# A change to a kernel

A Trainium2 kernel in Tile. Each change is traced through the code before it is run; then its result is given, and at the end why.

## The kernel

This version passes the check below.

~~~python
from contextlib import ExitStack
import concourse.bass as bass
import concourse.tile as tile
from concourse import mybir
from concourse.masks import make_identity
from concourse._compat import with_exitstack
F32 = mybir.dt.float32
AF = mybir.ActivationFunctionType
ALU = mybir.AluOpType
PSUM = bass.MemoryType.PSUM
P = 128
GC = 2
GT = GC * P
D = 512
KD = D // P
E = 1024
KE = E // P
FF = 2048
KF = FF // P
TAPS = 4
HIST = TAPS - 1
A_MIN = -200.0
A_SCALE = 2.0**-40
A_LOG_MAX = 88.0
class Mixer:
    def __init__(self, name, heads, state, c_at, mup_z, mup_conv, eps, norm_after_gate):
        self.name = name
        self.heads = heads
        self.head = E // heads
        self.state = state
        self.mup_z = mup_z
        self.mup_conv = mup_conv
        self.eps = eps
        self.norm_after_gate = norm_after_gate
        self.conv = E + 2 * state
        self.tiles = self.conv // P
        self.z0 = 0
        self.h0 = E
        self.bc0 = 2 * E
        self.dt0 = E + self.conv
        self.cols = self.dt0 + heads
        self.c_tile, self.c_part = c_at
MIX_A = Mixer("a", 16, 64, (KE, 64), 1.0, 1.0, 1e-6, True)
MIX_B = Mixer("b", 64, 128, (KE + 1, 0), 0.25, 0.5, 1e-5, False)
@with_exitstack
def hybrid_kernel(
    ctx: ExitStack,
    tc: tile.TileContext,
    x,
    a_in_w,
    a_conv_w,
    a_conv_b,
    a_dt_bias,
    a_A_log,
    a_D,
    a_norm_w,
    a_out_w,
    b_in_w,
    b_conv_w,
    b_conv_b,
    b_dt_bias,
    b_A_log,
    b_D,
    b_norm_w,
    b_out_w,
    in_gamma,
    in_beta,
    agg_w,
    agg_b,
    pn_gamma,
    pn_beta,
    d1_w,
    d1_b,
    d2_w,
    d2_b,
    bc_w,
    bc_b,
    gate_w,
    gate_b,
    out_gamma,
    out_beta,
    out,
):
    nc = tc.nc
    NB, S, _ = x.shape
    NCH = S // P
    NT = NB * NCH
    const = ctx.enter_context(tc.tile_pool(name="const", bufs=1))
    resid = ctx.enter_context(tc.tile_pool(name="resid", bufs=1))
    wts = ctx.enter_context(tc.tile_pool(name="wts", bufs=1))
    xt = [resid.tile([P, D], F32, tag=f"x{i}", name=f"x{i}") for i in range(NT)]
    x_rows = x.rearrange("b (c p) d -> (b c) p d", p=P)
    out_rows = out.rearrange("b (c p) d -> (b c) p d", p=P)
    def load_big(tag, shape, src, name, parts):
        t = wts.tile(shape, F32, tag=tag, name=name)
        v = src.rearrange("(k p) n -> p k n", p=P)
        for i, (k0, k1, n0, n1) in enumerate(parts):
            eng = nc.sync if i % 2 == 0 else nc.gpsimd
            eng.dma_start(t[:, k0:k1, n0:n1], v[:, k0:k1, n0:n1])
        return t
    nc.sync.dma_start(xt[0], x_rows[0])
    nc.gpsimd.dma_start(xt[1], x_rows[1])
    ident = const.tile([P, P], F32, tag="ident", name="ident")
    make_identity(nc, ident)
    ones = const.tile([P, P], F32, tag="ones", name="ones")
    nc.vector.memset(ones, 1.0)
    le = const.tile([P, P], F32, tag="le", name="le")
    nc.gpsimd.affine_select(
        out=le, in_=ones, compare_op=ALU.is_ge, fill=0.0, base=0, pattern=[[1, P]], channel_multiplier=-1
    )
    gt = const.tile([P, P], F32, tag="gt", name="gt")
    nc.gpsimd.affine_select(
        out=gt, in_=ones, compare_op=ALU.is_gt, fill=0.0, base=0, pattern=[[-1, P]], channel_multiplier=1
    )
    neg_half = const.tile([P, 1], F32, tag="neg_half", name="neg_half")
    nc.vector.memset(neg_half, -0.5)
    def rsqrt(v):
        nc.gpsimd.tensor_tensor(v, v, neg_half[: v.shape[0]], ALU.pow)
    def layer_stats(pool, src, eps, tag, name):
        n = src.shape[0]
        st = pool.tile([P, 6], F32, tag=f"st_{tag}", name=f"st_{name}")
        nc.vector.bn_stats(st[:n], src)
        mv = pool.tile([P, 2], F32, tag=f"mv_{tag}", name=f"mv_{name}")
        nc.vector.bn_aggr(mv[:n], st[:n])
        nc.vector.tensor_scalar_add(mv[:n, 1:2], mv[:n, 1:2], eps)
        rsqrt(mv[:n, 1:2])
        return mv[:n]
    def normalize(dst, src, mv):
        nc.vector.tensor_scalar(dst, src, mv[:, 0:1], mv[:, 1:2], ALU.subtract, ALU.mult)
    def mixer(m, in_w, conv_w, conv_b, dt_bias, A_log, Dv, norm_w, out_w, first):
        NH, HD, N = m.heads, m.head, m.state
        HB = 4
        HT = P // HD
        HALF = NH // 2
        CT = max(HD, 32)
        CG = P // CT
        HC = CT // HD
        HW = 2 * HC - 1
        stack = ExitStack()
        with stack:
            wk = stack.enter_context(tc.tile_pool(name=f"wk_{m.name}", bufs=1, reuse_waits="tile"))
            sm = stack.enter_context(tc.tile_pool(name=f"sm_{m.name}", bufs=2, reuse_waits="tile"))
            p_mm = stack.enter_context(tc.tile_pool(name=f"mm_{m.name}", bufs=3, space=PSUM))
            p_seg = stack.enter_context(tc.tile_pool(name=f"seg_{m.name}", bufs=2, space=PSUM))
            p_tp = stack.enter_context(tc.tile_pool(name=f"tp_{m.name}", bufs=1, space=PSUM))
            p_y = stack.enter_context(tc.tile_pool(name=f"y_{m.name}", bufs=2, space=PSUM))
            def mm(name):
                return p_mm.tile([P, 512], F32, tag="mm", name=name)
            cuts = [(m.bc0, m.cols), (m.h0, m.h0 + 512), (m.h0 + 512, m.bc0), (m.z0, 512), (512, m.h0)]
            w_in = load_big(
                "w1", [P, KD, m.cols], in_w, f"w_in_{m.name}", [(0, KD, n0, n1) for n0, n1 in cuts]
            )
            cw = wk.tile([P, m.tiles, TAPS], F32, tag="cw", name=f"cw_{m.name}")
            nc.sync.dma_start(cw, conv_w)
            cb = wk.tile([P, m.tiles], F32, tag="cb", name=f"cb_{m.name}")
            nc.sync.dma_start(cb, conv_b)
            nw = wk.tile([P, KE], F32, tag="nw", name=f"nw_{m.name}")
            nc.sync.dma_start(nw, norm_w)
            dtb = wk.tile([P, NH], F32, tag="dtb", name=f"dtb_{m.name}")
            nc.sync.dma_start(dtb, dt_bias.partition_broadcast(P))
            Ab = wk.tile([P, NH], F32, tag="Ab", name=f"Ab_{m.name}")
            nc.sync.dma_start(Ab, A_log.partition_broadcast(P))
            Dc = wk.tile([P, KE], F32, tag="Dc", name=f"Dc_{m.name}")
            d_heads = Dv.rearrange("(e h) -> h e", h=HT)
            for h in range(HT):
                nc.sync.dma_start(
                    Dc[h * HD : (h + 1) * HD, :], d_heads[h : h + 1, :].to_broadcast([HD, KE])
                )
            if first:
                for i in range(2, NT):
                    (nc.sync if i % 2 == 0 else nc.gpsimd).dma_start(xt[i], x_rows[i])
            w_out = load_big("w2", [P, KE, D], out_w, f"w_out_{m.name}", [(0, KE, 0, D)])
            nc.vector.tensor_scalar_mul(cw, cw, 0.5 * m.mup_conv)
            nc.vector.tensor_scalar_mul(cb, cb, 0.5)
            nc.vector.tensor_scalar_min(Ab, Ab, A_LOG_MAX)
            nc.scalar.activation(Ab, Ab, AF.Exp)
            nc.vector.tensor_scalar_mul(Ab, Ab, -A_SCALE)
            for e in range(KE):
                nc.vector.tensor_scalar_mul(w_out[:, e, :], w_out[:, e, :], nw[:, e : e + 1])
            hdts = [
                wk.tile([P, NH // HC, HW, HD], F32, tag=f"hdt{i}", name=f"hdt_{m.name}_{i}") for i in range(2)
            ]
            if HC > 1:
                for t in hdts:
                    nc.gpsimd.memset(t, 0.0)
            def front(b, g, prev_xnT):
                tag = f"{m.name}_{b}_{g}"
                xnT = wk.tile([P, KD, HIST + GT], F32, tag="xnT", name=f"xnT_{tag}", bufs=2)
                if g == 0:
                    nc.gpsimd.memset(xnT[:, :, 0:HIST], 0.0)
                else:
                    nc.gpsimd.tensor_copy(xnT[:, :, 0:HIST], prev_xnT[:, :, GT : GT + HIST])
                for c in range(GC):
                    i = b * NCH + g * GC + c
                    mv = layer_stats(sm, xt[i], 1e-5, "x", f"{tag}_{c}")
                    xn = wk.tile([P, D], F32, tag="xn", name=f"xn_{tag}_{c}")
                    normalize(xn, xt[i], mv)
                    tp = p_tp.tile([P, 512], F32, tag="tp", name=f"tpx_{tag}_{c}")
                    for k in range(KD):
                        nc.tensor.transpose(tp[:, k * P : (k + 1) * P], xn[:, k * P : (k + 1) * P], ident)
                    nc.scalar.copy(
                        xnT[:, :, HIST + c * P : HIST + (c + 1) * P], tp.rearrange("p (k t) -> p k t", k=KD)
                    )
                v = sm.tile([P, GC, NH], F32, tag="v", name=f"v_{tag}", bufs=1)
                for c in range(GC):
                    pd = mm(f"pd_{tag}_{c}")
                    for k in range(KD):
                        nc.tensor.matmul(
                            pd[:, :NH],
                            xnT[:, k, HIST + c * P : HIST + (c + 1) * P],
                            w_in[:, k, m.dt0 : m.dt0 + NH],
                            start=(k == 0),
                            stop=(k == KD - 1),
                        )
                    nc.vector.tensor_add(v[:, c, :], pd[:, :NH], dtb)
                dt = sm.tile([P, GC, NH], F32, tag="dt", name=f"dt_{tag}")
                nc.vector.tensor_scalar_max(dt, v, 0.0)
                nc.vector.scalar_tensor_tensor(v, dt, -2.0, v, ALU.mult, ALU.add)
                ex = sm.tile([P, GC, NH], F32, tag="ex", name=f"ex_{tag}", bufs=1)
                nc.scalar.activation(ex, v, AF.Exp)
                u1 = sm.tile([P, GC, NH], F32, tag="u1", name=f"u1_{tag}", bufs=1)
                nc.vector.tensor_scalar_add(u1, ex, 1.0)
                nc.scalar.activation(v, u1, AF.Ln)
                nc.vector.tensor_add(dt, dt, v)
                nc.vector.tensor_scalar_add(v, u1, -1.0)
                nc.vector.tensor_sub(ex, ex, v)
                nc.vector.reciprocal(u1, u1)
                nc.vector.tensor_mul(ex, ex, u1)
                nc.vector.tensor_add(dt, dt, ex)
                a = sm.tile([P, GC, NH], F32, tag="a", name=f"a_{tag}")
                nc.vector.tensor_mul(a, dt, Ab.unsqueeze(1).to_broadcast([P, GC, NH]))
                nc.vector.tensor_scalar(a, a, A_MIN * A_SCALE, 1.0 / A_SCALE, ALU.max, ALU.mult)
                Bc = wk.tile([N, GT], F32, tag="Bc", name=f"Bc_{tag}", bufs=2)
                Cc = wk.tile([N, GT], F32, tag="Cc", name=f"Cc_{tag}", bufs=2)
                hs = []
                for j in [*range(KE, m.tiles), *range(KE)]:
                    ps = mm(f"pc_{tag}_{j}")
                    for k in range(KD):
                        nc.tensor.matmul(
                            ps[:, : HIST + GT],
                            w_in[:, k, m.h0 + j * P : m.h0 + (j + 1) * P],
                            xnT[:, k, :],
                            start=(k == 0),
                            stop=(k == KD - 1),
                        )
                    u = wk.tile([P, GT], F32, tag="u", name=f"u_{tag}_{j}", bufs=2)
                    nc.scalar.activation(
                        u, ps[:, 0:GT], AF.Identity, bias=cb[:, j : j + 1], scale=cw[:, j, 0:1]
                    )
                    for k in range(1, TAPS):
                        nc.vector.scalar_tensor_tensor(
                            u, ps[:, k : k + GT], cw[:, j, k : k + 1], u, ALU.mult, ALU.add
                        )
                    th = wk.tile([P, GT], F32, tag="th", name=f"th_{tag}_{j}", bufs=2)
                    nc.scalar.activation(th, u, AF.Tanh)
                    if j >= KE:
                        if j == KE:
                            nc.vector.scalar_tensor_tensor(Bc, th[:N], 1.0, u[:N], ALU.add, ALU.mult)
                        if j == m.c_tile:
                            q = slice(m.c_part, m.c_part + N)
                            nc.vector.scalar_tensor_tensor(Cc, th[q], 1.0, u[q], ALU.add, ALU.mult)
                        continue
                    if j % 2 == 0:
                        hs.append(wk.tile([P, 2, GT], F32, tag="h", name=f"h_{tag}_{j}", bufs=7))
                    nc.vector.scalar_tensor_tensor(hs[-1][:, j % 2, :], th, 1.0, u, ALU.add, ALU.mult)
                return xnT, dt, a, Bc, Cc, hs
            gc = 0.5 * m.mup_z
            def gates(b, g, xnT):
                zs = []
                for r in range(KE // 2):
                    tag = f"{m.name}_{b}_{g}_{r}"
                    pz = mm(f"pz_{tag}")
                    for q in range(2):
                        e = 2 * r + q
                        for k in range(KD):
                            nc.tensor.matmul(
                                pz[:, q * GT : (q + 1) * GT],
                                w_in[:, k, m.z0 + e * P : m.z0 + (e + 1) * P],
                                xnT[:, k, HIST:],
                                start=(k == 0),
                                stop=(k == KD - 1),
                            )
                    tz = wk.tile([P, 512], F32, tag="t2k", name=f"tz_{tag}", bufs=4)
                    nc.scalar.activation(tz, pz, AF.Tanh, scale=gc)
                    z = wk.tile([P, 2, GT], F32, tag="z", name=f"z_{tag}", bufs=4)
                    nc.vector.scalar_tensor_tensor(z.rearrange("p e t -> p (e t)"), tz, 1.0, pz, ALU.add, ALU.mult)
                    zs.append(z)
                return zs
            def heads_of(ap):
                return ap.rearrange("p (h d) -> p h d", d=HD)
            def over_head(ap, parts, n):
                return ap.unsqueeze(2).to_broadcast([parts, n, HD])
            def packed(t, n):
                return t[:, n, 0::2, :]
            def chunk(b, g, c, fr, zs, Sp):
                xnT, dt, a, Bc, Cc, hs = fr
                ci = g * GC + c
                i = b * NCH + ci
                tag = f"{m.name}_{i}"
                cols = slice(c * P, (c + 1) * P)
                begin, end = ci == 0, ci == NCH - 1
                hdt = hdts[i % 2]
                for half in range(2):
                    tp = p_tp.tile([P, 512], F32, tag="tp", name=f"tph_{tag}_{half}")
                    for q in range(4):
                        nc.tensor.transpose(tp[:, q * P : (q + 1) * P], hs[half * 2 + q // 2][:, q % 2, cols], ident)
                    n = slice(half * HALF // HC, (half + 1) * HALF // HC)
                    nc.vector.tensor_mul(
                        packed(hdt, n),
                        tp.rearrange("p (n u d) -> p n u d", u=HC, d=HD),
                        dt[:, c, half * HALF : (half + 1) * HALF]
                        .rearrange("p (n u) -> p n u", u=HC)
                        .unsqueeze(3)
                        .to_broadcast([P, HALF // HC, HC, HD]),
                    )
                    for r in range(2 * half, 2 * half + 2):
                        nc.gpsimd.tensor_mul(
                            hs[r][:, :, cols],
                            hs[r][:, :, cols],
                            Dc[:, 2 * r : 2 * r + 2].unsqueeze(2).to_broadcast([P, 2, P]),
                        )
                pg = mm(f"pg_{tag}")
                nc.tensor.matmul(pg[:, :P], Bc[:, cols], Cc[:, cols], start=True, stop=True)
                Gm = wk.tile([P, P], F32, tag="Gm", name=f"Gm_{tag}", bufs=2)
                nc.vector.tensor_mul(Gm, pg[:, :P], le)
                if not begin:
                    pe = mm(f"pe_{tag}")
                    nc.tensor.matmul(pe[:, :NH], le, a[:, c, :], start=True, stop=True)
                    el = sm.tile([P, NH], F32, tag="el", name=f"el_{tag}", bufs=1)
                    nc.scalar.activation(el, pe[:, :NH], AF.Exp)
                if not end:
                    pr = mm(f"pr_{tag}")
                    nc.tensor.matmul(pr[:, :NH], gt, a[:, c, :], start=True, stop=True)
                    er = sm.tile([P, NH], F32, tag="er", name=f"er_{tag}", bufs=1)
                    nc.scalar.activation(er, pr[:, :NH], AF.Exp)
                if not begin and not end:
                    pt = mm(f"pt_{tag}")
                    nc.tensor.matmul(pt[:N, :NH], ones[:, :N], a[:, c, :], start=True, stop=True)
                    et = sm.tile([P, NH], F32, tag="et", name=f"et_{tag}", bufs=1)
                    nc.scalar.activation(et[:N], pt[:N, :NH], AF.Exp)
                sqs = []
                yf = wk.tile([P, KE, P], F32, tag="yf", name=f"yf_{tag}")
                for half in range(2):
                    hsl = slice(half * 512, (half + 1) * 512)
                    py = p_y.tile([P, 4, P], F32, tag="y", name=f"py_{tag}_{half}")
                    if not begin:
                        po = mm(f"po_{tag}_{half}")
                        nc.tensor.matmul(po, Cc[:, cols], Sp[:, hsl], start=True, stop=True)
                        tmp = wk.tile([P, 512], F32, tag="t2k", name=f"yo_{tag}_{half}", bufs=4)
                        nc.vector.tensor_mul(
                            heads_of(tmp),
                            heads_of(po),
                            over_head(el[:, half * HALF : (half + 1) * HALF], P, HALF),
                        )
                        for q in range(4):
                            nc.tensor.matmul(
                                py[:, q, :],
                                tmp[:, q * P : (q + 1) * P],
                                ident,
                                start=(q == 0),
                                stop=False,
                                skip_group_check=True,
                            )
                    started = [not begin] * CG
                    sets = [
                        [(e * HT + cg * HC + u, e, cg, u) for e in es for cg in range(CG)]
                        for es in ([(e,) for e in range(4 * half, 4 * half + 4)] if CG == 4 else [(4 * half, 4 * half + 1), (4 * half + 2, 4 * half + 3)])
                        for u in range(HC)
                    ]
                    for s, heads in enumerate(sets):
                        h0, step = heads[0][0], heads[1][0] - heads[0][0]
                        am = wk.tile([P, HB, P], F32, tag="am", name=f"am_{tag}_{half}_{s}", bufs=2)
                        nc.vector.tensor_mul(
                            am,
                            le.unsqueeze(1).to_broadcast([P, HB, P]),
                            a[:, c, h0 : h0 + (HB - 1) * step + 1 : step].unsqueeze(2).to_broadcast([P, HB, P]),
                        )
                        sg_ps = p_seg.tile([P, HB * P], F32, tag="seg", name=f"seg_{tag}_{half}_{s}")
                        nc.tensor.matmul(
                            sg_ps, gt, am.rearrange("p h l -> p (h l)"), start=True, stop=True
                        )
                        L = wk.tile([P, HB, P], F32, tag="L", name=f"L_{tag}_{half}_{s}", bufs=3)
                        nc.scalar.activation(L.rearrange("p h l -> p (h l)"), sg_ps, AF.Exp)
                        nc.vector.tensor_mul(L, L, Gm.unsqueeze(1).to_broadcast([P, HB, P]))
                        for hq, (h, e, cg, u) in enumerate(heads):
                            nc.tensor.matmul(
                                py[cg * CT : (cg + 1) * CT, e % 4, :],
                                hdt[:, h // HC, u : u + HC, :],
                                L[:, hq, :],
                                start=not started[cg],
                                stop=False,
                                skip_group_check=True,
                            )
                            started[cg] = True
                    yh = yf[:, half * 4 : (half + 1) * 4, :]
                    sq = wk.tile([P, 4, P], F32, tag="t2k", name=f"sq_{tag}_{half}", bufs=4)
                    for r in range(2):
                        nc.vector.tensor_add(
                            yh[:, 2 * r : 2 * r + 2, :], py[:, 2 * r : 2 * r + 2, :], hs[half * 2 + r][:, :, cols]
                        )
                    if not m.norm_after_gate:
                        nc.scalar.activation(sq, yh, AF.Square)
                    for r in range(2):
                        nc.gpsimd.tensor_mul(
                            yh[:, 2 * r : 2 * r + 2, :], yh[:, 2 * r : 2 * r + 2, :], zs[half * 2 + r][:, :, cols]
                        )
                    if m.norm_after_gate:
                        nc.scalar.activation(sq, yh, AF.Square, scale=gc)
                    sqs.append(sq)
                if not end:
                    hdr = wk.tile([P, E], F32, tag="hdr", name=f"hdr_{tag}")
                    nc.gpsimd.tensor_mul(
                        hdr.rearrange("p (n u d) -> p n u d", u=HC, d=HD),
                        packed(hdt, slice(0, NH // HC)),
                        er.rearrange("p (n u) -> p n u", u=HC).unsqueeze(3).to_broadcast([P, NH // HC, HC, HD]),
                    )
                    tp = p_tp.tile([P, 512], F32, tag="tp", name=f"tpb_{tag}")
                    nc.tensor.transpose(tp[:, :N], Bc[:, cols], ident[:N, :N])
                    Bt = wk.tile([P, N], F32, tag="Bt", name=f"Bt_{tag}")
                    nc.scalar.copy(Bt, tp[:, :N])
                    if begin:
                        Sp = wk.tile([N, E], F32, tag="S", name=f"S_{tag}")
                    else:
                        nc.gpsimd.tensor_mul(heads_of(Sp), heads_of(Sp), over_head(et[:N], N, NH))
                    for half in range(2):
                        hsl = slice(half * 512, (half + 1) * 512)
                        pst = mm(f"pst_{tag}_{half}")
                        nc.tensor.matmul(pst[:N, :], Bt, hdr[:, hsl], start=True, stop=True)
                        if begin:
                            nc.vector.tensor_copy(Sp[:, hsl], pst[:N, :])
                        else:
                            nc.vector.tensor_add(Sp[:, hsl], Sp[:, hsl], pst[:N, :])
                ssq = mm(f"ssq_{tag}")
                for e in range(KE):
                    nc.tensor.matmul(
                        ssq[:, 0:1], sqs[e // 4][:, e % 4, :], ones[:, 0:1], start=(e == 0), stop=(e == KE - 1)
                    )
                rs = sm.tile([P, 1], F32, tag="rs", name=f"rs_{tag}", bufs=1)
                nc.vector.tensor_scalar(rs, ssq[:, 0:1], 1.0 / E, m.eps, ALU.mult, ALU.add)
                rsqrt(rs)
                nc.vector.tensor_scalar_mul(rs, rs, gc)
                pout = mm(f"pout_{tag}")
                for e in range(KE):
                    nc.tensor.matmul(
                        pout, yf[:, e, :], w_out[:, e, :], start=(e == 0), stop=(e == KE - 1)
                    )
                nc.vector.scalar_tensor_tensor(xt[i], pout, rs, xt[i], ALU.mult, ALU.add)
                return Sp
            groups = [(b, g) for b in range(NB) for g in range(NCH // GC)]
            fr, Sp = front(0, 0, None), None
            for n, (b, g) in enumerate(groups):
                ahead = None
                if n + 1 < len(groups):
                    ahead = front(*groups[n + 1], fr[0])
                zs = gates(b, g, fr[0])
                for c in range(GC):
                    Sp = chunk(b, g, c, fr, zs, Sp)
                fr = ahead
    def ffn(r, last):
        stack = ExitStack()
        with stack:
            wk = stack.enter_context(tc.tile_pool(name=f"wk_f{r}", bufs=1, reuse_waits="tile"))
            sm = stack.enter_context(tc.tile_pool(name=f"sm_f{r}", bufs=4, reuse_waits="tile"))
            p_tp = stack.enter_context(tc.tile_pool(name=f"tp_f{r}", bufs=3, space=PSUM))
            p_g = stack.enter_context(tc.tile_pool(name=f"g_f{r}", bufs=3, space=PSUM))
            p_t = stack.enter_context(tc.tile_pool(name=f"t_f{r}", bufs=2, space=PSUM))
            def row(src, tag, parts=P):
                t = wk.tile([parts, D], F32, tag=tag, name=f"{tag}_{r}")
                nc.gpsimd.dma_start(t, src.partition_broadcast(parts))
                return t
            def col(src, tag, n):
                t = wk.tile([P, n], F32, tag=tag, name=f"{tag}_{r}")
                nc.sync.dma_start(t, src)
                return t
            gw = wk.tile([P, KD, D], F32, tag="gw", name=f"gw_{r}")
            nc.gpsimd.dma_start(gw, gate_w.rearrange("(k p) n -> p k n", p=P))
            gb = row(gate_b, "gb")
            ing, inb = col(in_gamma, "ing", KD), col(in_beta, "inb", KD)
            agb, d2b = row(agg_b, "agb", NB), row(d2_b, "d2b", NB)
            png, pnb = col(pn_gamma, "png", KD), col(pn_beta, "pnb", KD)
            d1b = col(d1_b, "d1b", KF)
            w_agg = wk.tile([P, KD, D], F32, tag="aggbc", name=f"agg_{r}")
            nc.sync.dma_start(w_agg, agg_w.rearrange("(k p) n -> p k n", p=P))
            w_d1 = load_big("w1", [P, KD, FF], d1_w, f"d1_{r}", [(0, KD, q * D, (q + 1) * D) for q in range(FF // D)])
            d2_rows = d2_w.rearrange("(s r) n -> s r n", s=2)
            w_d2 = [load_big("w2", [P, KF // 2, D], d2_rows[0], f"d2a_{r}", [(0, KE, 0, D)])]
            t = wk.tile([P, KF // 2, D], F32, tag="d2b_w", name=f"d2b_w_{r}")
            nc.gpsimd.dma_start(t, d2_rows[1].rearrange("(k p) n -> p k n", p=P))
            w_d2.append(t)
            gam, bet, bcb = row(out_gamma, "gam"), row(out_beta, "bet"), row(bc_b, "bcb")
            def spread(ap):
                return ap.unsqueeze(2).to_broadcast([P, ap.shape[1], NB])
            def to_columns(src, n, name):
                tp = p_tp.tile([P, 512], F32, tag="tp", name=name)
                for k in range(n):
                    nc.tensor.transpose(
                        tp[:, k * NB : (k + 1) * NB], src[:, k * P : (k + 1) * P], ident[:NB, :NB]
                    )
                return tp[:, : n * NB].rearrange("p (k b) -> p k b", k=n)
            def project(src, weight, n, name):
                ps = p_t.tile([P, D], F32, tag="t", name=name)
                for k in range(n):
                    nc.tensor.matmul(ps[:NB], src[:, k, :], weight(k), start=(k == 0), stop=(k == n - 1))
                return ps[:NB]
            xl = wk.tile([NB, D], F32, tag="row", name=f"xl_{r}")
            for b in range(NB):
                nc.sync.dma_start(xl[b : b + 1, :], xt[b * NCH + NCH - 1][P - 1 : P, :])
            for n, eps in enumerate((1e-5, 1e-6)):
                normalize(xl, xl, layer_stats(sm, xl, eps, "l", f"l{n}_{r}"))
            xlT = wk.tile([P, KD, NB], F32, tag="xlT", name=f"xlT_{r}")
            nc.vector.tensor_mul(xlT, to_columns(xl, KD, f"tpl_{r}"), spread(ing))
            nc.vector.tensor_add(xlT, xlT, spread(inb))
            th = wk.tile([NB, D], F32, tag="thought", name=f"thought_{r}")
            nc.vector.tensor_add(th, project(xlT, lambda k: w_agg[:, k, :], KD, f"agg_ps_{r}"), agb)
            for s in range(4):
                tag = f"{r}_{s}"
                tn = wk.tile([NB, D], F32, tag="row", name=f"tn_{tag}")
                normalize(tn, th, layer_stats(sm, th, 1e-6, "l", f"t{tag}"))
                tnT = sm.tile([P, KD, NB], F32, tag="tnT", name=f"tnT_{tag}")
                nc.vector.tensor_mul(tnT, to_columns(tn, KD, f"tpt_{tag}"), spread(png))
                nc.vector.tensor_add(tnT, tnT, spread(pnb))
                hT = sm.tile([P, KF, NB], F32, tag="hT", name=f"hT_{tag}")
                for q in range(FF // D):
                    ps = project(tnT, lambda k: w_d1[:, k, q * D : (q + 1) * D], KD, f"d1_ps_{tag}_{q}")
                    hr = sm.tile([NB, D], F32, tag="hr", name=f"hr_{tag}_{q}", bufs=2)
                    nc.scalar.copy(hr, ps)
                    blocks = slice(q * KD, (q + 1) * KD)
                    nc.vector.tensor_add(
                        hT[:, blocks, :], to_columns(hr, KD, f"tph_{tag}_{q}"), spread(d1b[:, blocks])
                    )
                nc.scalar.activation(hT, hT, AF.Gelu)
                ps = project(hT, lambda k: w_d2[k // KE][:, k % KE, :], KF, f"d2_ps_{tag}")
                nc.vector.tensor_add(th, th, d2b)
                nc.vector.tensor_add(th, th, ps)
            w_bc = wk.tile([P, KD, D], F32, tag="aggbc", name=f"bc_{r}")
            nc.sync.dma_start(w_bc, bc_w.rearrange("(k p) n -> p k n", p=P))
            nc.vector.tensor_scalar_mul(bcb, bcb, 0.5)
            thT = wk.tile([P, KD, NB], F32, tag="xlT", name=f"thT_{r}")
            nc.vector.tensor_copy(thT, to_columns(th, KD, f"tpth_{r}"))
            hbc = []
            for b in range(NB):
                rep = wk.tile([P, KD, P], F32, tag="xnT", name=f"rep_{r}_{b}", bufs=3)
                nc.vector.tensor_copy(rep, thT[:, :, b : b + 1].to_broadcast([P, KD, P]))
                ps = p_g.tile([P, 512], F32, tag="g", name=f"bc_ps_{r}_{b}")
                for k in range(KD):
                    nc.tensor.matmul(ps, rep[:, k, :], w_bc[:, k, :], start=(k == 0), stop=(k == KD - 1))
                t = wk.tile([P, D], F32, tag=f"hbc{b}", name=f"hbc_{r}_{b}")
                nc.vector.scalar_tensor_tensor(t, ps, 0.5, bcb, ALU.mult, ALU.add)
                hbc.append(t)
            for i in range(NT):
                tag = f"{r}_{i}"
                mv = layer_stats(sm, xt[i], 1e-5, "g", f"g{tag}")
                xn = wk.tile([P, D], F32, tag="xn", name=f"xn_f{tag}", bufs=5)
                normalize(xn, xt[i], mv)
                tp = p_tp.tile([P, 512], F32, tag="tp", name=f"tpg_{tag}")
                for k in range(KD):
                    nc.tensor.transpose(tp[:, k * P : (k + 1) * P], xn[:, k * P : (k + 1) * P], ident)
                xnT = wk.tile([P, KD, P], F32, tag="xnT", name=f"xnT_f{tag}", bufs=3)
                nc.scalar.copy(xnT.rearrange("p k t -> p (k t)"), tp)
                ps = p_g.tile([P, 512], F32, tag="g", name=f"g_ps_{tag}")
                for k in range(KD):
                    nc.tensor.matmul(ps, xnT[:, k, :], gw[:, k, :], start=(k == 0), stop=(k == KD - 1))
                sg = wk.tile([P, D], F32, tag="sg", name=f"sg_{tag}", bufs=5)
                nc.vector.tensor_add(sg, ps, gb)
                nc.scalar.activation(sg, sg, AF.Tanh, scale=0.5)
                nc.vector.scalar_tensor_tensor(sg, sg, 1.0, hbc[i // NCH], ALU.add, ALU.mult)
                nc.gpsimd.tensor_add(xn, xn, sg)
                mv = layer_stats(sm, xn, 1e-6, "o", f"o{tag}")
                normalize(xn, xn, mv)
                nc.gpsimd.tensor_mul(xn, xn, gam)
                nc.gpsimd.tensor_add(xn, xn, bet)
                nc.vector.tensor_add(xt[i], xt[i], xn)
                if last:
                    nc.sync.dma_start(out_rows[i], xt[i])
    mixer(MIX_A, a_in_w, a_conv_w, a_conv_b, a_dt_bias, a_A_log, a_D, a_norm_w, a_out_w, True)
    ffn(0, False)
    mixer(MIX_B, b_in_w, b_conv_w, b_conv_b, b_dt_bias, b_A_log, b_D, b_norm_w, b_out_w, False)
    ffn(1, True)
def _columns(v):
    return v.reshape(-1, P).T
def _taps(w):
    return w.reshape(-1, P, TAPS).transpose(1, 0, 2)
_A, _B, _F = "L0_attn_a_", "L0_attn_b_", "L0_ffn_"
_INS = [
    (_A + "x", None),
    (_A + "in_proj_w", lambda w: w.T),
    (_A + "conv_w", _taps),
    (_A + "conv_b", _columns),
    (_A + "dt_bias", None),
    (_A + "A_log", None),
    (_A + "D", None),
    (_A + "norm_w", _columns),
    (_A + "out_proj_w", lambda w: w.T),
    (_B + "in_proj_w", None),
    (_B + "conv_w", _taps),
    (_B + "conv_b", _columns),
    (_B + "dt_bias", None),
    (_B + "A_log", None),
    (_B + "D", None),
    (_B + "norm_w", _columns),
    (_B + "out_proj_w", None),
    (_F + "in_gamma", _columns),
    (_F + "in_beta", _columns),
    (_F + "agg_w", None),
    (_F + "agg_b", None),
    (_F + "pn_gamma", _columns),
    (_F + "pn_beta", _columns),
    (_F + "d1_w", None),
    (_F + "d1_b", _columns),
    (_F + "d2_w", None),
    (_F + "d2_b", None),
    (_F + "bc_w", None),
    (_F + "bc_b", None),
    (_F + "gate_w", None),
    (_F + "gate_b", None),
    (_F + "out_gamma", None),
    (_F + "out_beta", None),
]
def kernel(**inputs):
    import numpy as _np
    import concourse.bacc as _bacc
    from concourse.bass_utils import run_bass_kernel_spmd as _run
    nc = _bacc.Bacc("TRN2", target_bir_lowering=False, num_devices=1)
    arrays, args = {}, []
    for name, lay in _INS:
        a = _np.asarray(inputs[name])
        a = _np.ascontiguousarray(lay(a) if lay else a)
        arrays[f"in_{name}"] = a
        args.append(nc.dram_tensor(f"in_{name}", a.shape, mybir.dt.from_np(a.dtype), kind="ExternalInput").ap())
    shape = inputs[_A + "x"].shape
    args.append(nc.dram_tensor("out_0", shape, F32, kind="ExternalOutput").ap())
    with tile.TileContext(nc) as tc:
        hybrid_kernel(tc, *args)
    r = _run(nc, [arrays], core_ids=[0])
    return r.results[0]["out_0"]
~~~

## The check

Each version is built for the chip and then run in the instruction-level simulator with its race detector on. The run must end, and the outputs must be finite and agree with the reference within bounds. A version can fail by a data race, a semaphore race, a deadlock, NaN or inf, wrong values, a read of memory that it has not written, or a refusal by the build. The simulator fills memory that was never written with NaN and refuses most reads of bytes that still belong to an earlier tile. Tile gives a tile its slot at its first write; tiles of one tag take their slots in the order in which the code first writes them, while other ready work may be reordered; a deadlock over slots is found when the kernel is built.

## Change 1, to the kernel above

~~~diff
--- before.py
+++ after.py
@@ -22,6 +22,7 @@
 A_MIN = -200.0
 A_SCALE = 2.0**-40
 A_LOG_MAX = 88.0
+A_ROUND = 1.5 * 2.0**17
 class Mixer:
     def __init__(self, name, heads, state, c_at, mup_z, mup_conv, eps, norm_after_gate):
         self.name = name
@@ -136,14 +137,16 @@
         CG = P // CT
         HC = CT // HD
         HW = 2 * HC - 1
+        TS = NH // 16
+        HP = max(NH, 32)
         stack = ExitStack()
         with stack:
             wk = stack.enter_context(tc.tile_pool(name=f"wk_{m.name}", bufs=1, reuse_waits="tile"))
             sm = stack.enter_context(tc.tile_pool(name=f"sm_{m.name}", bufs=2, reuse_waits="tile"))
             p_mm = stack.enter_context(tc.tile_pool(name=f"mm_{m.name}", bufs=3, space=PSUM))
             p_seg = stack.enter_context(tc.tile_pool(name=f"seg_{m.name}", bufs=2, space=PSUM))
-            p_tp = stack.enter_context(tc.tile_pool(name=f"tp_{m.name}", bufs=1, space=PSUM))
-            p_y = stack.enter_context(tc.tile_pool(name=f"y_{m.name}", bufs=2, space=PSUM))
+            p_y = stack.enter_context(tc.tile_pool(name=f"y_{m.name}", bufs=1, space=PSUM))
+            dram = stack.enter_context(tc.tile_pool(name=f"cs_{m.name}", bufs=2, space=bass.MemoryType.DRAM))
             def mm(name):
                 return p_mm.tile([P, 512], F32, tag="mm", name=name)
             cuts = [(m.bc0, m.cols), (m.h0, m.h0 + 512), (m.h0 + 512, m.bc0), (m.z0, 512), (512, m.h0)]
@@ -183,6 +186,25 @@
             if HC > 1:
                 for t in hdts:
                     nc.gpsimd.memset(t, 0.0)
+            eye = ident.rearrange("p (r w) -> p r w", w=32)
+            pick = wk.tile([P, TS], F32, tag="pick", name=f"pick_{m.name}")
+            for t in range(TS):
+                nc.vector.tensor_reduce(
+                    pick[:, t : t + 1], eye[:, :, 2 * t : 2 * t + 2], mybir.AxisListType.XY, ALU.add
+                )
+            heads4 = wk.tile([P, HB], F32, tag="heads4", name=f"heads4_{m.name}")
+            for h in range(HB):
+                nc.vector.tensor_reduce(
+                    heads4[:, h : h + 1], eye[:, :, 8 + h : 13 + h : 4], mybir.AxisListType.XY, ALU.add
+                )
+            pasts, sums = [], []
+            for i in range(2):
+                past = wk.tile([P, TS, P], F32, tag=f"past{i}", name=f"past_{m.name}_{i}")
+                nc.vector.tensor_scalar_mul(past, pick.unsqueeze(2).to_broadcast([P, TS, P]), -1.0)
+                upto = wk.tile([P, HB, P], F32, tag=f"upto{i}", name=f"upto_{m.name}_{i}")
+                nc.vector.tensor_copy(upto, heads4.unsqueeze(2).to_broadcast([P, HB, P]))
+                pasts.append(past)
+                sums.append(upto)
             def front(b, g, prev_xnT):
                 tag = f"{m.name}_{b}_{g}"
                 xnT = wk.tile([P, KD, HIST + GT], F32, tag="xnT", name=f"xnT_{tag}", bufs=2)
@@ -195,7 +217,7 @@
                     mv = layer_stats(sm, xt[i], 1e-5, "x", f"{tag}_{c}")
                     xn = wk.tile([P, D], F32, tag="xn", name=f"xn_{tag}_{c}")
                     normalize(xn, xt[i], mv)
-                    tp = p_tp.tile([P, 512], F32, tag="tp", name=f"tpx_{tag}_{c}")
+                    tp = mm(f"tpx_{tag}_{c}")
                     for k in range(KD):
                         nc.tensor.transpose(tp[:, k * P : (k + 1) * P], xn[:, k * P : (k + 1) * P], ident)
                     nc.scalar.copy(
@@ -218,7 +240,8 @@
                 nc.vector.scalar_tensor_tensor(v, dt, -2.0, v, ALU.mult, ALU.add)
                 ex = sm.tile([P, GC, NH], F32, tag="ex", name=f"ex_{tag}", bufs=1)
                 nc.scalar.activation(ex, v, AF.Exp)
-                u1 = sm.tile([P, GC, NH], F32, tag="u1", name=f"u1_{tag}", bufs=1)
+                u1 = wk.tile([P, 512], F32, tag="t2k", name=f"u1_{tag}", bufs=3)
+                u1 = u1[:, : GC * NH].rearrange("p (c h) -> p c h", c=GC)
                 nc.vector.tensor_scalar_add(u1, ex, 1.0)
                 nc.scalar.activation(v, u1, AF.Ln)
                 nc.vector.tensor_add(dt, dt, v)
@@ -230,6 +253,30 @@
                 a = sm.tile([P, GC, NH], F32, tag="a", name=f"a_{tag}")
                 nc.vector.tensor_mul(a, dt, Ab.unsqueeze(1).to_broadcast([P, GC, NH]))
                 nc.vector.tensor_scalar(a, a, A_MIN * A_SCALE, 1.0 / A_SCALE, ALU.max, ALU.mult)
+                parts = wk.tile([P, 512], F32, tag="t2k", name=f"parts_{tag}", bufs=3)
+                parts = parts[:, : GC * 2 * HP].rearrange("p (c i h) -> p c i h", c=GC, i=2)
+                if HP > NH:
+                    nc.gpsimd.memset(parts, 0.0)
+                hi, lo = parts[:, :, 0, :NH], parts[:, :, 1, :NH]
+                nc.vector.tensor_scalar(hi, a, A_ROUND, A_ROUND, ALU.add, ALU.subtract)
+                nc.vector.tensor_sub(lo, a, hi)
+                pcs = mm(f"pcs_{tag}")
+                for c in range(GC):
+                    nc.tensor.matmul(
+                        pcs[: 2 * HP, c * P : (c + 1) * P],
+                        parts[:, c, :, :].rearrange("p i h -> p (i h)"),
+                        le,
+                        start=True,
+                        stop=True,
+                    )
+                ncs = wk.tile([P, 512], F32, tag="t2k", name=f"ncs_{tag}", bufs=3)
+                ncs = ncs[:, :GT].rearrange("p (c l) -> p c l", c=GC)
+                nc.scalar.mul(
+                    ncs[: 2 * HP], pcs[: 2 * HP, :GT].rearrange("p (c l) -> p c l", c=GC), -1.0
+                )
+                cs = dram.tile([2, NH, GC, P], F32, tag="cs", name=f"csd_{tag}")
+                for i in range(2):
+                    nc.sync.dma_start(cs[i], ncs[i * HP : i * HP + NH])
                 Bc = wk.tile([N, GT], F32, tag="Bc", name=f"Bc_{tag}", bufs=2)
                 Cc = wk.tile([N, GT], F32, tag="Cc", name=f"Cc_{tag}", bufs=2)
                 hs = []
@@ -263,7 +310,7 @@
                     if j % 2 == 0:
                         hs.append(wk.tile([P, 2, GT], F32, tag="h", name=f"h_{tag}_{j}", bufs=7))
                     nc.vector.scalar_tensor_tensor(hs[-1][:, j % 2, :], th, 1.0, u, ALU.add, ALU.mult)
-                return xnT, dt, a, Bc, Cc, hs
+                return xnT, dt, a, cs, Bc, Cc, hs
             gc = 0.5 * m.mup_z
             def gates(b, g, xnT):
                 zs = []
@@ -280,7 +327,7 @@
                                 start=(k == 0),
                                 stop=(k == KD - 1),
                             )
-                    tz = wk.tile([P, 512], F32, tag="t2k", name=f"tz_{tag}", bufs=4)
+                    tz = wk.tile([P, 512], F32, tag="t2k", name=f"tz_{tag}", bufs=3)
                     nc.scalar.activation(tz, pz, AF.Tanh, scale=gc)
                     z = wk.tile([P, 2, GT], F32, tag="z", name=f"z_{tag}", bufs=4)
                     nc.vector.scalar_tensor_tensor(z.rearrange("p e t -> p (e t)"), tz, 1.0, pz, ALU.add, ALU.mult)
@@ -293,7 +340,7 @@
             def packed(t, n):
                 return t[:, n, 0::2, :]
             def chunk(b, g, c, fr, zs, Sp):
-                xnT, dt, a, Bc, Cc, hs = fr
+                xnT, dt, a, cs, Bc, Cc, hs = fr
                 ci = g * GC + c
                 i = b * NCH + ci
                 tag = f"{m.name}_{i}"
@@ -301,7 +348,7 @@
                 begin, end = ci == 0, ci == NCH - 1
                 hdt = hdts[i % 2]
                 for half in range(2):
-                    tp = p_tp.tile([P, 512], F32, tag="tp", name=f"tph_{tag}_{half}")
+                    tp = mm(f"tph_{tag}_{half}")
                     for q in range(4):
                         nc.tensor.transpose(tp[:, q * P : (q + 1) * P], hs[half * 2 + q // 2][:, q % 2, cols], ident)
                     n = slice(half * HALF // HC, (half + 1) * HALF // HC)
@@ -319,6 +366,16 @@
                             hs[r][:, :, cols],
                             Dc[:, 2 * r : 2 * r + 2].unsqueeze(2).to_broadcast([P, 2, P]),
                         )
+                past, upto = pasts[i % 2], sums[i % 2]
+                for r in range(4):
+                    h0, step = (r // 2 * 8 + r % 2, 2) if CG == 4 else (4 * r, 1)
+                    rows = cs.rearrange("i (t h) c l -> i t h c l", t=TS)[:, :, h0 : h0 + 3 * step + 1 : step, c, :]
+                    for j in range(2):
+                        nc.sync.dma_start(
+                            past[32 * r + 8 + 4 * j : 32 * r + 12 + 4 * j], rows[j].rearrange("t h l -> h t l")
+                        )
+                    for t in range(TS):
+                        nc.sync.dma_start(upto[32 * r + 2 * t : 32 * r + 2 * t + 2], rows[:, t])
                 pg = mm(f"pg_{tag}")
                 nc.tensor.matmul(pg[:, :P], Bc[:, cols], Cc[:, cols], start=True, stop=True)
                 Gm = wk.tile([P, P], F32, tag="Gm", name=f"Gm_{tag}", bufs=2)
@@ -339,14 +396,13 @@
                     et = sm.tile([P, NH], F32, tag="et", name=f"et_{tag}", bufs=1)
                     nc.scalar.activation(et[:N], pt[:N, :NH], AF.Exp)
                 sqs = []
-                yf = wk.tile([P, KE, P], F32, tag="yf", name=f"yf_{tag}")
                 for half in range(2):
                     hsl = slice(half * 512, (half + 1) * 512)
                     py = p_y.tile([P, 4, P], F32, tag="y", name=f"py_{tag}_{half}")
                     if not begin:
                         po = mm(f"po_{tag}_{half}")
                         nc.tensor.matmul(po, Cc[:, cols], Sp[:, hsl], start=True, stop=True)
-                        tmp = wk.tile([P, 512], F32, tag="t2k", name=f"yo_{tag}_{half}", bufs=4)
+                        tmp = wk.tile([P, 512], F32, tag="t2k", name=f"yo_{tag}_{half}", bufs=3)
                         nc.vector.tensor_mul(
                             heads_of(tmp),
                             heads_of(po),
@@ -362,50 +418,46 @@
                                 skip_group_check=True,
                             )
                     started = [not begin] * CG
-                    sets = [
-                        [(e * HT + cg * HC + u, e, cg, u) for e in es for cg in range(CG)]
-                        for es in ([(e,) for e in range(4 * half, 4 * half + 4)] if CG == 4 else [(4 * half, 4 * half + 1), (4 * half + 2, 4 * half + 3)])
-                        for u in range(HC)
-                    ]
-                    for s, heads in enumerate(sets):
-                        h0, step = heads[0][0], heads[1][0] - heads[0][0]
-                        am = wk.tile([P, HB, P], F32, tag="am", name=f"am_{tag}_{half}_{s}", bufs=2)
-                        nc.vector.tensor_mul(
-                            am,
-                            le.unsqueeze(1).to_broadcast([P, HB, P]),
-                            a[:, c, h0 : h0 + (HB - 1) * step + 1 : step].unsqueeze(2).to_broadcast([P, HB, P]),
-                        )
-                        sg_ps = p_seg.tile([P, HB * P], F32, tag="seg", name=f"seg_{tag}_{half}_{s}")
-                        nc.tensor.matmul(
-                            sg_ps, gt, am.rearrange("p h l -> p (h l)"), start=True, stop=True
-                        )
-                        L = wk.tile([P, HB, P], F32, tag="L", name=f"L_{tag}_{half}_{s}", bufs=3)
-                        nc.scalar.activation(L.rearrange("p h l -> p (h l)"), sg_ps, AF.Exp)
-                        nc.vector.tensor_mul(L, L, Gm.unsqueeze(1).to_broadcast([P, HB, P]))
-                        for hq, (h, e, cg, u) in enumerate(heads):
-                            nc.tensor.matmul(
-                                py[cg * CT : (cg + 1) * CT, e % 4, :],
-                                hdt[:, h // HC, u : u + HC, :],
-                                L[:, hq, :],
-                                start=not started[cg],
-                                stop=False,
-                                skip_group_check=True,
+                    for t in range(2 * half, 2 * half + 2) if CG == 4 else (0,):
+                        for r0 in (0, 2) if CG == 4 else (2 * half,):
+                            sg_ps = p_seg.tile([P, 2, HB, P], F32, tag="seg", name=f"seg_{tag}_{t}_{r0}")
+                            for r in (r0, r0 + 1):
+                                rows = slice(32 * r, 32 * r + 16)
+                                nc.tensor.matmul(
+                                    sg_ps[:, r - r0], past[rows, t, :], upto[rows], start=True, stop=True
+                                )
+                            L = wk.tile([P, 2, HB, P], F32, tag="L", name=f"L_{tag}_{t}_{r0}", bufs=2)
+                            nc.scalar.activation(L, sg_ps, AF.Exp)
+                            Lr = L.rearrange("p r h l -> p (r h) l")
+                            nc.vector.scalar_tensor_tensor(
+                                Lr, Lr, 1.0, Gm.unsqueeze(1).to_broadcast([P, 2 * HB, P]), ALU.min, ALU.mult
                             )
-                            started[cg] = True
-                    yh = yf[:, half * 4 : (half + 1) * 4, :]
-                    sq = wk.tile([P, 4, P], F32, tag="t2k", name=f"sq_{tag}_{half}", bufs=4)
+                            for r in (r0, r0 + 1):
+                                for hq in range(HB):
+                                    if CG == 4:
+                                        e, cg, u = 2 * t + r // 2, hq, r % 2
+                                    else:
+                                        e, cg, u = 2 * r + hq // 2, hq % 2, 0
+                                    h = e * HT + cg * HC + u
+                                    nc.tensor.matmul(
+                                        py[cg * CT : (cg + 1) * CT, e % 4, :],
+                                        hdt[:, h // HC, u : u + HC, :],
+                                        L[:, r - r0, hq, :],
+                                        start=not started[cg],
+                                        stop=False,
+                                        skip_group_check=True,
+                                    )
+                                    started[cg] = True
+                    sq = wk.tile([P, 4, P], F32, tag="t2k", name=f"sq_{tag}_{half}", bufs=3)
                     for r in range(2):
-                        nc.vector.tensor_add(
-                            yh[:, 2 * r : 2 * r + 2, :], py[:, 2 * r : 2 * r + 2, :], hs[half * 2 + r][:, :, cols]
-                        )
-                    if not m.norm_after_gate:
-                        nc.scalar.activation(sq, yh, AF.Square)
-                    for r in range(2):
-                        nc.gpsimd.tensor_mul(
-                            yh[:, 2 * r : 2 * r + 2, :], yh[:, 2 * r : 2 * r + 2, :], zs[half * 2 + r][:, :, cols]
-                        )
-                    if m.norm_after_gate:
-                        nc.scalar.activation(sq, yh, AF.Square, scale=gc)
+                        yh = hs[half * 2 + r][:, :, cols]
+                        nc.vector.tensor_add(yh, py[:, 2 * r : 2 * r + 2, :], yh)
+                        sr = sq[:, 2 * r : 2 * r + 2, :]
+                        if not m.norm_after_gate:
+                            nc.scalar.activation(sr, yh, AF.Square)
+                        nc.gpsimd.tensor_mul(yh, yh, zs[half * 2 + r][:, :, cols])
+                        if m.norm_after_gate:
+                            nc.scalar.activation(sr, yh, AF.Square, scale=gc)
                     sqs.append(sq)
                 if not end:
                     hdr = wk.tile([P, E], F32, tag="hdr", name=f"hdr_{tag}")
@@ -414,7 +466,7 @@
                         packed(hdt, slice(0, NH // HC)),
                         er.rearrange("p (n u) -> p n u", u=HC).unsqueeze(3).to_broadcast([P, NH // HC, HC, HD]),
                     )
-                    tp = p_tp.tile([P, 512], F32, tag="tp", name=f"tpb_{tag}")
+                    tp = mm(f"tpb_{tag}")
                     nc.tensor.transpose(tp[:, :N], Bc[:, cols], ident[:N, :N])
                     Bt = wk.tile([P, N], F32, tag="Bt", name=f"Bt_{tag}")
                     nc.scalar.copy(Bt, tp[:, :N])
@@ -442,7 +494,7 @@
                 pout = mm(f"pout_{tag}")
                 for e in range(KE):
                     nc.tensor.matmul(
-                        pout, yf[:, e, :], w_out[:, e, :], start=(e == 0), stop=(e == KE - 1)
+                        pout, hs[e // 2][:, e % 2, cols], w_out[:, e, :], start=(e == 0), stop=(e == KE - 1)
                     )
                 nc.vector.scalar_tensor_tensor(xt[i], pout, rs, xt[i], ALU.mult, ALU.add)
                 return Sp
~~~

### Trace

1. Hunks in order.
- `A_ROUND`, `TS = NH // 16` (A: 1, B: 4), `HP = max(NH, 32)` (A: 32, B: 64).
- `p_tp` removed, `p_y` 2 to 1 buf, DRAM pool `cs`.
- New constants `pick`, `heads4`, `past0/1`, `upto0/1`.
- All transposes move to tag `mm`.
- `u1`, `parts`, `ncs` join tag `t2k`, which drops to 3 bufs.
- Cumulative sums go through `pcs`, `ncs`, then `cs`; `front` returns `cs`.
- `chunk` DMAs `cs` into rows of `past` and `upto`.
- `yf` and `am` removed; `sg_ps` and `L` become [P, 2, 4, 128]; y is built in place in `hs`, and `pout` reads `hs`.

2. PSUM. `mm` 3 banks, `seg` 2 × 4096 B = 4 banks, `y` 1 bank: 8 of 8. `sg_ps[:, r - r0]` is 512 fp32, one bank per matmul. Rows `32*r` and `32*r+32` are different row tiles. The Trainium skill, "PSUM — Partial Sum Buffer", forbids different row tiles writing one bank together. Here r0 and r0+1 take separate banks, and reuse of a slot waits for the Exp read. No collision there.

3. SBUF per partition, mixer B (the larger), against about 208 KiB = 212992 B. `wts`: w1 = max(4·2368·4 = 37888, 32768), w2 16384; sum 54272. `const` about 2080. `wk` after the change: cw 160, cb, nw, Dc about 128, dtb and Ab 512, hdt 2 × 32·3·16·4 = 12288, xnT 2 × 4144, xn 2048, Bc and Cc 4096, u and th 4096, h 14336, z 8192, t2k 6144, Gm 1024, L 8192, hdr 4096, Bt 512, S 4096, past 4096, upto 4096. Sum about 86400. The shape of `x` is left out, so `resid` (NT × 2048) cannot be added. Growth: removed yf 4096, am 4096, L 6144, one t2k 2048, u1 512 = 16896; added L 8192, past and upto 8192, 64 small = 16448. Net shrinkage of about 450 B, so space closes.

4. Do three `t2k` slots deadlock? In `front`, `u1` is released after `tensor_mul(ex, ex, u1)`, `parts` after the `pcs` matmuls, `ncs` after two DMAs; none depends on a later `t2k` tile. In `chunk` the write order is tmp0, sq0, tmp1, sq1. sq0 and sq1 live until `ssq`. tmp0 is freed by its four matmuls, tmp1 likewise, before sq1 is first written; peak is sq0 plus tmp1, then sq0 plus sq1 = 2. Fits.

5. `mm` with 3 slots and the transposes added: each tile is consumed by its next reader, whose inputs come from earlier code. `py` half 1 with one buf waits for the two `tensor_add` reads of half 0, which need no later tile. Tag `h` still has 7 slots; `hs` is now also read by `pout`, the last step of chunk c = 1. `front(ahead)` needs its eighth `h` tile while holding an `mm` slot order: `pc_j` for j = 6 is first written before `gates`' `pz` and the chunk's `mm` tiles. The question is whether `pc_6` can release its slot without the `h` slot.

6. Test. `ps` is read by the `u` activation and three tap ops only; `u` and `th` have 2 bufs. j = 6 and j = 7 take the two `u` slots, both PSUM tiles are released, and the final `scalar_tensor_tensor` into `hs[3]` waits. No later code needs `u` or `th` until the next `front`. The chunks of the current group finish with `pout`, free four `h` tiles, and the wait ends. The next `front` follows those chunks in code. No cycle.

7. Selectors. `eye[p, r, w]` is 1 where p = 32r + w. `pick[p, t]` = 1 where p mod 32 is 2t or 2t+1. `heads4[p, h]` uses slice `8+h : 13+h : 4` = {8+h, 12+h}; for h = 3 that is {11, 15}. `past` is initialised to −pick over all partitions, `upto` to heads4. Both are fully written before the DMAs.

8. The product over rows 32r..32r+15. `past` rows 8..11 hold hi of four heads, 12..15 lo, as `ncs` = −cumsum at column s. `upto` rows 2t, 2t+1 hold (hi, lo) for set t, also −cumsum, at column l. Rows 0..7: past = −1 on rows 2t, 2t+1, giving +cs[l]. Rows 8..15: heads4 picks head hq, giving −cs[s]. Result cs[l] − cs[s] = sum of a over s < k ≤ l, as the old `gt`·(`le`·a). For A only rows 0, 1 are overwritten; rows 2..7 are zero on both sides.

9. Head mapping. B (HD 16, HT 8, CT 32, CG 4, HC 2): h = 8(2t + r//2) + 2hq + r%2 = 16t + (r//2·8 + r%2) + 2hq, matching `h0`, step 2; r = 3 gives 9, 11, 13, 15. A (HT 2, CG 2, HC 1): h = 2(2r + hq//2) + hq%2 = 4r + hq, matching `4 * r`, step 1. Shapes: `rows[j]` as [4, TS, 128] against `past[4 rows]`; `rows[:, t]` [2, 4, 128] against `upto[2 rows]`. `cs[i]` is written from `ncs[i*HP : i*HP+NH]`: A partitions 0..15 and 32..47, inside the 64 written; padding is closed by `memset(parts, 0.0)`. `parts[:, c]` is contiguous, so the merge is valid.

10. Overflow. For s > l the old exponent was an empty sum, 0. Now it is cs[l] − cs[s] = minus the sum of a over l < k ≤ s, which is positive, since a ≤ 0, clamped at −200 per step, up to 127 × 200. `nc.scalar.activation(L, sg_ps, AF.Exp)` runs over the whole tile before any mask. fp32 exp overflows above 88.7, that is a mean |a| above 0.7 over 127 steps. With a = dt·(−exp(A_log)), zero bias and A = 1, softplus near 0 gives dt about 0.69 to 0.8, so one such head already sits at the edge; any of 80 heads with larger A exceeds it. The drawn values are left out.

11. The next line, `ALU.min` with 1.0 then `mult` by `Gm`, turns inf into 1 and multiplies by the zero from `le`, so the outputs stay finite. The inf still exists in `L` between the two instructions, "on the way". The Trainium skill, "ScalarE activation tables: per-element evaluation and per-set limits", says large inputs select a saturation cubic, and does not say whether exp saturates to inf or a finite value.

12. In-place y. `hs[..][:, :, cols]` is read by the transposes, scaled by `Dc`, then added to `py`, per chunk columns; `hdr` uses `hdt`, not `hs`. `started[cg]` clears the bank per quadrant on the first write only: B start at e = 4·half for each cg, later columns overwrite at u = 0 and add at u = 1. For A, 64-partition groups likewise. Precision: hi is a multiple of 2^-6, sums below 25600 are exact in 24 bits.

13. Weighing. Space, banks, slots, indices and values close. The one open place is the unmasked Exp at step 10: overflow depends on the inputs, not on schedule, and is likely given the clamps at −200 and 88 that the kernel carries. The `min` line repairs the output but not the intermediate. The forecast is a failure by inf in `L`, with a pass as the close alternative, closed by `ALU.min, ALU.mult`.

Verdict before the run: it produces NaN or inf (chance of passing: 45 in 100).

### Result

The version produced NaN or inf.

~~~text
NonfiniteError: dt.float32@seg_a_0_0_0_690_set:[[1024, 128], [1, 1024]]_acted has 65024 nonfinite elements, 49.609375%
~~~

## Trying a fix

Step 10 found it: `seg_a_0_0_0` is mixer A's first `sg_ps`; 65024 = 8 × 128 × 127 / 2 is the count of entries with s > l in eight heads, 49.609375%. The exponent must be capped at 0 before `Exp`; the later `ALU.min` is too late.

~~~diff
--- before.py
+++ after.py
@@ -428,6 +428,7 @@
                                 )
                             L = wk.tile([P, 2, HB, P], F32, tag="L", name=f"L_{tag}_{t}_{r0}", bufs=2)
-                            nc.scalar.activation(L, sg_ps, AF.Exp)
                             Lr = L.rearrange("p r h l -> p (r h) l")
+                            nc.vector.tensor_scalar_min(Lr, sg_ps.rearrange("p r h l -> p (r h) l"), 0.0)
+                            nc.scalar.activation(Lr, Lr, AF.Exp)
                             nc.vector.scalar_tensor_tensor(
                                 Lr, Lr, 1.0, Gm.unsqueeze(1).to_broadcast([P, 2 * HB, P]), ALU.min, ALU.mult
~~~

Entries with s <= l are sums of nonpositive terms, so the cap leaves them but for rounding; the rest become 0, `Exp` gives about 1, and `Gm` masks them. No tile is added: `L` only gets its first write from `nc.vector`, and `sg_ps` is freed by that read. The remaining risk is a later fault hidden by the early stop, such as rounding of the large cumulative sums against the bounds. Chance of passing: 85 in 100.

The patched version passed the check.

The pass confirms that the overflow was the only fault that the check meets: with the cap, space, slots, indices and values hold too in the simulator (not run on a chip). The patch cures the fault, since `Exp` no longer receives a positive exponent. It gives up reading `sg_ps` directly by `Exp` and adds one Vector instruction per segment tile. The exponent need not be capped at exactly 0: any cap from 0 to about 88 keeps `Exp` finite while the `ALU.min` with 1.0 stays. With the cap at 0, that `ALU.min` is redundant but for rounding. No other `Exp` needs mending.

## Why change 1 failed

The rule comes from the check and the message: a nonfinite value on the way fails, although `ALU.min, ALU.mult` follows and the outputs would be finite. A mask keeps the result of an exponential finite only if it acts on the exponent; a mask after it can repair only what is read later. The first kernel was protected by `gt` times `am`, an empty sum of 0 for s > l.

By the code, min with 1.0 and the zero in `Gm` would turn inf, or a saturated finite value, into 0, so likely only the checker objects (not run on a chip).

The trace in hindsight. Step 10 decided it, and step 11 noted that `min` comes too late. Because the inputs are left out, step 10 took a head with dt about 0.7 and A = 1 as its example, which overflows only over about 127 steps. Entries with s <= l cannot overflow, so the count means the whole triangle: single steps already overflow, each above about 88.7, likely at the −200 clamp. The case was far from the edge. Step 3 did not need the left-out shape of `x`: the kernel before the change fits, and the change takes less space. The build succeeded, which settles space and the slot questions of steps 4 to 6. The message settles step 11's doubt for the simulator only: its Exp gives a nonfinite value. The failing run did not test the values of steps 9 and 12; the patched version did, and they agreed within the bounds.

To carry over. When a masked sum feeding `AF.Exp` is replaced by a difference of cumulative sums, compute the sign and largest size of the exponent in the masked triangle, and check whether the mask is applied before the Exp or only after it.
